# A change to a kernel

A Trainium2 kernel in Tile. Each change is traced through the code before it is run; then its result is given, and at the end why.

## The inputs

From the reference program:

~~~python
kernel_name = 'mk_gnn_resnorm_d1_gnn_128_8f17db'
def setup_inputs(seed: int = 0):
    np.random.seed(seed)
    _w = jnp.asarray
    def _rec_inputs():
        import jax
        import jax.numpy as jnp
        _gk = jax.random.key(seed)
        x = -0.0008691 + 1 * jax.random.normal(jax.random.fold_in(_gk, 1), (50000, 128), jnp.float32)
        _s = jax.random.randint(jax.random.fold_in(_gk, 2), (800000,), 0, 50000, jnp.int32)
        _d = jax.random.randint(jax.random.fold_in(_gk, 3), (800000,), 0, 50000, jnp.int32)
        _loop = jnp.arange(50000, dtype=jnp.int32)
        src = jnp.concatenate([_s, _d, _loop])
        dst = jnp.concatenate([_d, _s, _loop])
        _o = jnp.argsort(dst, stable=True)
        src = src[_o]
        dst = dst[_o]
        edge_type_2 = jax.random.randint(jax.random.fold_in(_gk, 12), (1650000,), 0, 2, jnp.int32)
        return x, src, dst, edge_type_2
    x, src, dst, edge_type_2 = _rec_inputs()
    def _L0_gnn_setup():
        import jax, jax.numpy as jnp
        import numpy as np
        IN_DIM = 128
        OUT_DIM = 128
        N_NODES = 10000
        N_EDGES = 640000
        key = jax.random.key(seed)
        ks = jax.random.split(key, 9)
        X = jax.random.normal(ks[0], (N_NODES, IN_DIM), dtype=jnp.float32)
        edge_index = jax.random.randint(ks[1], (2, N_EDGES), 0, N_NODES, dtype=jnp.int64)
        edge_types = jax.random.randint(ks[2], (N_EDGES,), 0, 2, dtype=jnp.int64)
        s = 1.0 / np.sqrt(IN_DIM)
        W_data = jax.random.uniform(ks[3], (OUT_DIM, IN_DIM), minval=-s, maxval=s, dtype=jnp.float32)
        b_data = jax.random.uniform(ks[4], (OUT_DIM,), minval=-s, maxval=s, dtype=jnp.float32)
        W_control = jax.random.uniform(ks[5], (OUT_DIM, IN_DIM), minval=-s, maxval=s, dtype=jnp.float32)
        b_control = jax.random.uniform(ks[6], (OUT_DIM,), minval=-s, maxval=s, dtype=jnp.float32)
        W_self = jax.random.uniform(ks[7], (OUT_DIM, IN_DIM), minval=-s, maxval=s, dtype=jnp.float32)
        b_self = jax.random.uniform(ks[8], (OUT_DIM,), minval=-s, maxval=s, dtype=jnp.float32)
        return {'X': X, 'edge_index': edge_index, 'edge_types': edge_types, 'W_data': W_data, 'b_data': b_data, 'W_control': W_control, 'b_control': b_control, 'W_self': W_self, 'b_self': b_self}
    _L0_gnn_all = _L0_gnn_setup()
    _L0_gnn_in = {k: v for k, v in _L0_gnn_all.items() if k in ('W_data', 'b_data', 'W_control', 'b_control', 'W_self', 'b_self', )}
    del _L0_gnn_all
    return {
        "x": x,
        "src": src,
        "dst": dst,
        "edge_type_2": edge_type_2,
        "L0_gnn_W_data": _L0_gnn_in["W_data"],
        "L0_gnn_b_data": _L0_gnn_in["b_data"],
        "L0_gnn_W_control": _L0_gnn_in["W_control"],
        "L0_gnn_b_control": _L0_gnn_in["b_control"],
        "L0_gnn_W_self": _L0_gnn_in["W_self"],
        "L0_gnn_b_self": _L0_gnn_in["b_self"],
    }
~~~

## The kernel

This version passes the check below. Parts that the changes do not touch are left out, as marked.

~~~python
import numpy as np
from contextlib import ExitStack
import concourse.bacc as bacc
import concourse.bass as bass
import concourse.tile as tile
from concourse import mybir
from concourse._compat import with_exitstack
from concourse.bass_utils import run_bass_kernel_spmd
from concourse.masks import make_identity
F32 = mybir.dt.float32
BF16 = mybir.dt.bfloat16
U8 = mybir.dt.uint8
I32 = mybir.dt.int32
AF = mybir.ActivationFunctionType
ALU = mybir.AluOpType
AX = mybir.AxisListType
SP = mybir.EngineType.SP
ACT = mybir.EngineType.Activation
DVE = mybir.EngineType.DVE
N = 50000
D = 128
ROW = 4 * D
E = 1650000
P = 128
EPS = 1e-5
CH = 128
DST_PAD = 65536
R = 14
W = 64
Q = 2
PASS = 7
B = 124
C = R * Q
F = 53
LATE = 10
FX = LATE + F
R1 = R + 1
H = R + 1
C1 = Q * R1
SIZES = [P] * R
SIZE = sum(SIZES)
CE = Q * SIZE
S = 80
LOAD = 28
BE = CE + Q * (F + S)
NBLK = 2 + (E + LATE - CE) // BE
REST = E + LATE - CE - (NBLK - 2) * BE
REST_ROWS = [min(n, max(0, REST - q * SIZE - sum(SIZES[:r]))) for q in range(Q) for r, n in enumerate(SIZES)]
RCH = sum(n > 0 for n in REST_ROWS)
assert len(SIZES) == R and sum(REST_ROWS) == REST
GB = 10
GROUPS = -(-NBLK // GB)
GC = GB * C1
AHEAD = 2
SLOTS = 5
FAR = 4
ALONE = 2 * (FAR + 1)
RAHEAD = 5
LOOP = 2048.0
COLS = 256
LANE = 32
STACK = 2 * LANE + GB
U = 35
CPP = -(-(-(-E // CH) + U) // P)
NCH = CPP * P
EPAD = NCH * CH
BIG = 16384.0
NB = 125
BLOCKS = N // NB
G = 8
BGROUPS = BLOCKS // G
QB = -(-BLOCKS // P)
assert NB * BLOCKS == N and G * BGROUPS == BLOCKS and (QB * P) % G == 0 and NCH < BIG
TBL = GROUPS * GB
GS = GB * Q
PAD = 16
SPAN = 8
WIDE = SPAN * B
WG = -(-NBLK // SPAN)
CLAMPED = "it was clamped to this"
def plain(b):
    return b == 0 or b >= NBLK - 1
def row_bcast(ap, n=P):
    return bass.AP(tensor=ap.tensor, offset=ap.offset, ap=[[0, n], *ap.ap])
def straight(ctx, tc, c, x, x_t, edges_t, edges_f, edges_1, dst_first, first_p, out):
    nc = tc.nc
    keep = ctx.enter_context(tc.tile_pool(name="keep", bufs=1))
    keep_ps = ctx.enter_context(tc.tile_pool(name="keep_ps", bufs=1, space=bass.MemoryType.PSUM))
    eds = ctx.enter_context(tc.tile_pool(name="eds", bufs=2))
    ohp = ctx.enter_context(tc.tile_pool(name="ohp", bufs=AHEAD + 1))
    gat = ctx.enter_context(tc.tile_pool(name="gat", bufs=SLOTS))
    one = ctx.enter_context(tc.tile_pool(name="one", bufs=ALONE))
    fil = ctx.enter_context(tc.tile_pool(name="fil", bufs=2))
    stp = ctx.enter_context(tc.tile_pool(name="stp", bufs=3))
    ps = ctx.enter_context(tc.tile_pool(name="ps", bufs=2, space=bass.MemoryType.PSUM))
    ps_r = ctx.enter_context(tc.tile_pool(name="ps_r", bufs=1, space=bass.MemoryType.PSUM))
    ps_l = ctx.enter_context(tc.tile_pool(name="ps_l", bufs=1, space=bass.MemoryType.PSUM))
    ps_o = ctx.enter_context(tc.tile_pool(name="ps_o", bufs=1, space=bass.MemoryType.PSUM))
    ctx.enter_context(tc.manual_schedule())
    idx0 = keep.tile([P, C1], I32, name="idx0")
    nc.sync.dma_start(idx0, edges_t[:, :C1])
    num = keep.tile([P, 2 * W], F32, name="num")
    nc.gpsimd.iota(num, pattern=[[1, 2 * W]], base=0, channel_multiplier=0,
                   allow_small_or_imprecise_dtypes=True)
    FILL = Q * FX + C1
    small = keep_ps.tile([P, 2 * W + FX + 2 * FILL + 2], F32, name="small")
    num_ps, rank_no_ps = small[:, :2 * W], small[:, 2 * W:2 * W + FX]
    lists = [small[:, 2 * W + FX + i * FILL:][:, :FILL] for i in range(2)]
    sums_at = [small[:Q * FX, 2 * W + FX + 2 * FILL + i:][:, :1] for i in range(2)]
    ones_b = keep.tile([P, P], BF16, name="ones_b")
    nc.vector.memset(ones_b, 1.0)
    below = keep.tile([P, P], BF16, name="below")
    nc.gpsimd.affine_select(out=below, in_=ones_b, pattern=[[1, P]], compare_op=ALU.is_gt, fill=0.0,
                            base=0, channel_multiplier=-1)
    nc.vector.tensor_copy(num_ps, num)
    rank_no = keep.tile([P, FX], F32, name="rank_no")
    nc.vector.tensor_scalar(rank_no, num[:, :FX], -LOOP - LATE, None, op0=ALU.add)
    nc.vector.tensor_copy(rank_no_ps, rank_no)
    node_no = keep.tile([Q * FX, 2 * P], F32, name="node_no")
    nc.gpsimd.iota(node_no, pattern=[[1, 2 * P]], base=1, channel_multiplier=0,
                   allow_small_or_imprecise_dtypes=True)
    to_row = keep.tile([P, 2, P], BF16, name="to_row")
    nc.vector.memset(to_row, 0.0)
    for t in range(2):
        nc.vector.memset(to_row[:, t, t:t + 1], 1.0)
    bias = keep.tile([3, D], F32, name="bias")
    for i, b in enumerate((c["b_data"], c["b_ctrl"], c["b_self"])):
        nc.scalar.dma_start(bias[i:i + 1, :], row_bcast(b, 1))
    own_w = keep.tile([P, 2 * D], F32, name="own_w")
    nc.vector.tensor_copy(own_w[:, :D], c["wselfT"])
    nc.vector.tensor_copy(own_w[:, D:], c["ident"])
    ones_f = keep.tile([P, 1], F32, name="ones_f")
    nc.vector.memset(ones_f, 1.0)
    runs = keep.tile([P, 4, PAD + GS + 1], F32, name="runs")
    nc.vector.memset(runs, 0.0)
    fills_f = keep.tile([P, 1], F32, name="fills_f")
    nc.vector.memset(fills_f, float(F))
    last_f = keep.tile([P, 1], F32, name="last_f")
    nc.vector.memset(last_f, float(COLS - 1))
    row_of = keep.tile([STACK, GB], BF16, name="row_of")
    nc.vector.memset(row_of, 0.0)
    for m in range(3):
        nc.vector.tensor_scalar(row_of[m * LANE:m * LANE + GB, :], c["ident"][:GB, :GB], float(COLS ** m), None, op0=ALU.mult)
    loads = {}
    col_g, rk_g, stay_g, cb_g, vp_g, late_g = {}, {}, {}, {}, {}, {}
    stats = keep.tile([P, 2, 2, GROUPS], F32, name="stats")
    nc.vector.memset(stats, 0.0)
    most = keep.tile([P, GROUPS], F32, name="most")
    one_g, off_g = {}, {}
    def offsets(g):
        off = eds.tile([GB * Q, S], I32, name="off")
        nc.vector.tensor_scalar(off, one_g.pop(g), float(ROW), float((N - 1) * ROW), op0=ALU.mult, op1=ALU.min)
        off_g[g] = off
    def load_edges(g):
        t = eds.tile([P, 3, GB, C1], I32, name="sdt", bufs=1)
        nc.sync.dma_start(t.rearrange("p m b c -> p (m b c)"), edges_t[:, g * 3 * GC:(g + 1) * 3 * GC])
        f = eds.tile([GB, 3, Q * FX], I32, name="sdt_f", bufs=1)
        nc.sync.dma_start(f.rearrange("b m f -> b (m f)"), edges_f[g * GB:(g + 1) * GB, :])
        one = eds.tile([GB * Q, S], I32, name="sd1", bufs=1)
        nc.sync.dma_start(one, edges_1[g * GB * Q:(g + 1) * GB * Q, :])
        one_g[g] = one
        loads[g] = {n: t[:, m] for m, n in enumerate("sdt")} | {n + "f": f[:, m] for m, n in enumerate("sdt")}
    load_edges(0)
    BL = TBL
    first_i = keep.tile([P, BL, Q], I32, name="first_i")
    nc.sync.dma_start(first_i.rearrange("p b q -> p (b q)"), row_bcast(dst_first))
    base = keep.tile([P, BL, 1], F32, name="base")
    nc.vector.tensor_scalar(base, first_i[:, :, 0:1], 0.0, float(N - B), op0=ALU.max, op1=ALU.min)
    nc.vector.memset(base[:, 0:1, :], 0.0)
    nc.vector.memset(base[:, NBLK - 1:, :], float(N - B))
    before = keep.tile([P, BL, 1], F32, name="before")
    nc.vector.tensor_scalar(before, base, -1.0, None, op0=ALU.add)
    begin = keep.tile([P, BL, Q], F32, name="begin")
    nc.vector.tensor_tensor(begin, first_i, base.to_broadcast([P, BL, Q]), op=ALU.subtract)
    nc.vector.tensor_scalar(begin, begin, 0.0, float(B - W), op0=ALU.max, op1=ALU.min)
    two_p = keep.tile([GB, 2, Q * GROUPS], I32, name="two_p")
    nc.sync.dma_start(two_p, first_p.rearrange("b (m g) -> b m g", m=2))
    base_p = keep.tile([GB, Q * GROUPS], F32, name="base_p")
    nc.vector.tensor_scalar(base_p, two_p[:, 1, :], 0.0, float(N - B), op0=ALU.max, op1=ALU.min)
    begin_p = keep.tile([GB, Q * GROUPS], F32, name="begin_p")
    nc.vector.tensor_tensor(begin_p, two_p[:, 0, :], base_p, op=ALU.subtract)
    nc.vector.tensor_scalar(begin_p, begin_p, 0.0, float(B - W), op0=ALU.max, op1=ALU.min)
    nc.vector.tensor_tensor(begin_p, begin_p, base_p, op=ALU.add)
    nc.vector.tensor_tensor(begin, begin, base.to_broadcast([P, BL, Q]), op=ALU.add)
    wide = keep.tile([1, WG, SPAN], F32, name="wide")
    bases_f = keep.tile([1, WG * SPAN], F32, name="bases_f")
    first_of_span = bases_f.rearrange("o (w s) -> o w s", s=SPAN)
    within = keep.tile([1, WG, SPAN], F32, name="within")
    at_i = keep.tile([1, WG * SPAN, 4], I32, name="at_i")
    base_i = keep.tile([1, WG, 2 * SPAN], I32, name="base_i")
    shift = keep.tile([1, NBLK], F32, name="shift")
    def block_numbers():
        nc.vector.memset(bases_f, float(N - B))
        nc.vector.tensor_copy(bases_f[:, :NBLK], base[0:1, :NBLK, 0])
        nc.vector.tensor_scalar(wide, first_of_span[:, :, 0:1].to_broadcast([1, WG, SPAN]), float(N - WIDE), None, op0=ALU.min)
# ... lines 196 to 204 left out
    RING = 3
    sums = [keep.tile([P, 3, 2 * B], F32, name=f"sums{i}") for i in range(RING)]
    def clear_sums():
        for t in sums:
            nc.vector.memset(t, 0.0)
            nc.vector.memset(t[0:3, 2, :], 1.0)
            nc.vector.memset(t[0:2, 2, :], 0.0)
    def columns_of(d, t, first, name):
        nz = eds.tile(list(d.shape), F32, name="nz" + name, bufs=1)
        one = ones_f[:d.shape[0], :, None] if len(d.shape) == 3 else ones_f[:d.shape[0], :]
        nc.vector.scalar_tensor_tensor(nz, t, 0.0, one.to_broadcast(list(d.shape)), op0=ALU.not_equal, op1=ALU.mult)
        rel = eds.tile(list(d.shape), F32, name="rel" + name, bufs=1)
        for r, a, f in first(rel, d):
            nc.vector.tensor_tensor(r, a, f, op=ALU.subtract)
        col = eds.tile(list(d.shape), F32, name="col" + name, bufs=1 if name else 2)
        nc.vector.scalar_tensor_tensor(col, nz, float(W), rel, op0=ALU.mult, op1=ALU.add)
        return col, rel, nz
    def check(d, rel, at, name):
        chk = eds.tile(list(d.shape), F32, name="chk" + name, bufs=1)
        nc.vector.scalar_tensor_tensor(chk, d, float(DST_PAD), rel, op0=ALU.is_lt, op1=ALU.mult)
        axes = AX.XY if len(d.shape) == 3 else AX.X
        nc.vector.tensor_reduce(at[0], chk, axes, ALU.min)
        nc.vector.tensor_reduce(at[1], chk, axes, ALU.max)
    def packed(src, col):
        lim = eds.tile(list(col.shape), F32, name="lim", bufs=1)
        nc.vector.scalar_tensor_tensor(lim, col, 0.0, last_f[:, :, None].to_broadcast(list(col.shape)),
                                       op0=ALU.max, op1=ALU.min)
        v = eds.tile(list(col.shape), F32, name="v")
        nc.vector.scalar_tensor_tensor(v, src, float(COLS), lim, op0=ALU.mult, op1=ALU.add)
        return v
    def columns(g):
        for _ in column_steps(g):
            pass
    def column_steps(g):
# ... lines 239 to 242 left out
        def first_of(rel, d):
            yield (rel.rearrange(steps, r=R1), d.rearrange(steps, r=R1),
                   first[:, :, :, None].to_broadcast([P, GB, Q, R1]))
        def first_of_f(rel, d):
            each = "b (q f) -> b q f"
            yield (rel.rearrange(each, f=FX), d.rearrange(each, f=FX),
                   begin_p.rearrange("b (q g) -> b q g", q=Q)[:, :, g:g + 1].to_broadcast([GB, Q, FX]))
        h = eds.tile([P, GB, Q, H], BF16, name="h_loop", bufs=1)
# ... lines 251 to 256 left out
        rank = ps_r.tile([P, GB * Q, H], F32, name="rank")
# ... lines 258 to 262 left out
        col_f, rel_f, _ = columns_of(a["df"], a["tf"], first_of_f, "_f")
        check(a["df"], rel_f, [stats[:GB, 1, m, g:g + 1] for m in range(2)], "_f")
        v = packed(a["s"], col)
        v_f = eds.tile([STACK, Q * FX], BF16, name="v_f")
        nc.vector.memset(v_f, 0.0)
        hi = eds.tile([GB, Q * FX], I32, name="hi", bufs=1)
        nc.vector.tensor_single_scalar(hi, a["sf"], COLS.bit_length() - 1, op=ALU.logical_shift_right)
        low = eds.tile([GB, Q * FX], F32, name="low", bufs=1)
# ... lines 271 to 277 left out
        cb = eds.tile([P, GB, C1], F32, name="cb")
        nc.vector.scalar_tensor_tensor(cb, nz, float(P), a["d"], op0=ALU.mult, op1=ALU.add)
        nc.vector.tensor_tensor(cb, cb, before[:, g * GB:(g + 1) * GB, :].to_broadcast([P, GB, C1]), op=ALU.subtract)
        rk = eds.tile([P, GB, C1], F32, name="rk")
        of_step = rk.rearrange("p b (q r) -> p (b q) r", r=R1)
        nc.vector.scalar_tensor_tensor(of_step, hs_[:, :, :R1], -LOOP, rank[:, :, :R1], op0=ALU.mult, op1=ALU.add)
        at = Q if g == 0 else 0
        n = (min((g + 1) * GB, NBLK - 1) - g * GB) * Q
        up, low = runs[:, :2], runs[:, 2:]
        nc.vector.scalar_tensor_tensor(up[:, 0, PAD + 1:], rank[:, :, R], -1.0, fills_f.to_broadcast([P, GS]),
                                       op0=ALU.mult, op1=ALU.add)
        if g == 0:
            nc.vector.memset(up[:, 0, PAD:PAD + 1 + at], 0.0)
        else:
            nc.vector.tensor_tensor(up[:, 0, PAD:PAD + 1], late_g[g - 1][:, GS:], late_g[g - 1][:, GS:], op=ALU.max)
        by, i = 1, 0
        while by <= GS:
            nc.vector.tensor_tensor(up[:, 1 - i, PAD:], up[:, i, PAD:], up[:, i, PAD - by:PAD + GS + 1 - by], op=ALU.add)
            by, i = 2 * by, 1 - i
        total = up[:, i, PAD:]
        yield
        least, by, i = up[:, i, :], 1, 0
        while by <= GS:
            nc.vector.tensor_tensor(low[:, i, PAD:], least[:, PAD:], least[:, PAD - by:PAD + GS + 1 - by], op=ALU.min)
            least, by, i = low[:, i, :], 2 * by, 1 - i
        late = eds.tile([P, GS + 1], F32, name="late")
        nc.vector.tensor_tensor(late, total, least[:, PAD:], op=ALU.subtract)
        late_g[g] = late
        if n > at:
            nc.vector.tensor_reduce(most[:, g:g + 1], late[:, at + 1:n + 1], AX.X, ALU.max)
        else:
            nc.vector.memset(most[:, g:g + 1], 0.0)
        nc.vector.tensor_tensor(of_step, of_step, late[:, :GS, None].to_broadcast([P, GS, R1]), op=ALU.subtract)
        stay = eds.tile([P, GB, C1], F32, name="stay")
        nc.vector.scalar_tensor_tensor(stay, rk, F - LOOP, v, op0=ALU.is_ge, op1=ALU.mult)
        col_g[g], rk_g[g], stay_g[g], cb_g[g], vp_g[g] = col, rk, stay, cb, v_f
        if g == GROUPS - 1:
            idxs[NBLK - 1] = a["s"][:, NBLK - 1 - g * GB, :]
    def spread(b):
        if plain(b):
            return
        g, i = divmod(b, GB)
        vf = lists[b % 2][:, :Q * FX]
        nc.tensor.matmul(vf, row_of[:, i:i + 1].to_broadcast([STACK, P]), vp_g[g], start=True, stop=True)
    def fill(b):
        if plain(b):
            return
        g, i = divmod(b, GB)
        two = lists[b % 2]
        vf, cb = two[:, :Q * FX], two[:, Q * FX:]
        nc.vector.tensor_copy(cb, cb_g[g][:, i, :])
        m = fil.tile([P, C1, FX], F32, name="m", bufs=1)
        nc.vector.tensor_tensor(m, rk_g[g][:, i, :, None].to_broadcast([P, C1, FX]),
                                rank_no_ps[:, None, :].to_broadcast([P, C1, FX]), op=ALU.is_equal)
        new = fil.tile([P, C1, FX], F32, name="new", bufs=1)
        nc.vector.tensor_tensor(new.rearrange("p (q r) f -> p q r f", r=R1), m.rearrange("p (q r) f -> p q r f", r=R1),
                                vf.rearrange("p (q f) -> p q f", f=FX)[:, :, None, :].to_broadcast([P, Q, R1, FX]),
                                op=ALU.mult)
        v = fil.tile([P, C1], F32, name="v_new")
        nc.vector.tensor_reduce(v, new, AX.X, ALU.add)
        vi = fil.tile([P, C1], I32, name="vi")
        nc.vector.tensor_tensor(vi, v, stay_g[g][:, i, :], op=ALU.add)
        idx = fil.tile([P, C1], I32, name="idx", bufs=RAHEAD + 2)
        nc.vector.tensor_single_scalar(idx, vi, COLS.bit_length() - 1, op=ALU.logical_shift_right)
        nc.vector.scalar_tensor_tensor(col_g[g][:, i, :], idx, -float(COLS), vi, op0=ALU.mult, op1=ALU.add)
        idxs[b] = idx
        old = fil.tile([P, C1, FX], F32, name="new", bufs=1)
        nc.vector.tensor_tensor(old, m, cb[:, :, None].to_broadcast([P, C1, FX]), op=ALU.mult)
        by = fil.tile([P, Q, FX], BF16, name="by")
        with nc.allow_low_precision(reason="whole numbers below 256, one of them not 0"):
            nc.vector.tensor_reduce(by, old.rearrange("p (q r) f -> p q f r", r=R1), AX.X, ALU.add)
        bys[b] = by
    def left_out_columns(b):
        if not plain(b):
            pc = sums_at[b % 2]
            nc.tensor.matmul(pc, bys.pop(b).rearrange("p q f -> p (q f)"), ones_b[:, 0:1], start=True, stop=True)
            pcs[b] = pc
    def left_out_matrix(b):
        if not plain(b):
            z = fil.tile([Q * FX, 2, P], BF16, name="z", bufs=RAHEAD + 1)
            at = fil.tile([Q * FX, 1], F32, name="at")
            nc.vector.tensor_copy(at, pcs.pop(b))
            nc.vector.tensor_scalar(z.rearrange("p t n -> p (t n)"), node_no, at, None, op0=ALU.is_equal)
            zs[b] = z
    def left_out_numbers(b):
        if not plain(b):
            z = zs.pop(b)
            pl = ps_l.tile([P, 3, P], F32, name="pl")
            nc.tensor.matmul(pl[:, :2, :].rearrange("p t n -> p (t n)"), ones_b[:Q * FX, :],
                             z.rearrange("p t n -> p (t n)"), start=True, stop=True)
            for t in range(2):
                nc.tensor.matmul(pl[:, 2, :], to_row[:Q * FX, t, :], z[:, t, :], start=t == 0, stop=t == 1)
            pls[b] = pl
    def left_out_rows(b):
        if not plain(b):
            rows = pls[b][:, :2, :B]
            nc.vector.tensor_tensor(rows, rows, xTs[b][:, None, :].to_broadcast([P, 2, B]), op=ALU.mult)
    def chunks_of(b, q):
        n = RCH if b == NBLK - 1 else C if b < NBLK else 0
        return range(q * R, max(q * R, min((q + 1) * R, n)))
    def column(k):
        return k // R * R1 + k % R
    def steps_of(b):
        return [q for q in range(Q) if len(chunks_of(b, q))]
    def passes_of(b):
        of = 2 if b == NBLK - 1 else PASS
        for p in range(C // of):
            q = p * of // R
            yield q, [k for k in chunks_of(b, q) if k // of == p]
    idxs = {0: idx0}
    bys, pcs, zs, pls, bases = {}, {}, {}, {}, {}
    ys, ohs, cnts, accs, xTs, pos, hs, mvs, sds, os_ = {}, {}, {}, {}, {}, {}, {}, {}, {}, {}
    x_t_bytes = x_t.bitcast(U8)
    out_bytes = out.rearrange("n d -> (n d)").bitcast(U8)
    wides, places = {}, {}
    def window(b):
        if b % SPAN:
            return
        n = min(SPAN, NBLK - b)
        w = b // SPAN
        _, regs = nc.values_load_multi_w_load_instructions(
            base_i[0:1, w, :1 + n], engines=[SP], min_val=0, max_val=(N - B) * ROW,
            skip_runtime_bounds_check_because=CLAMPED)
        for i in range(n):
            bases[b + i] = regs[1 + i]
        at = nc.s_assert_within(regs[0], 0, (N - WIDE) * 4, skip_runtime_bounds_check_because=CLAMPED)
        xw = stp.tile([P, WIDE], F32, name="xw")
        nc.sync.dma_start(xw.bitcast(U8), x_t_bytes[:, bass.ds(at, 4 * WIDE)])
        wides[w] = xw
    def positions(b):
        _, regs = nc.values_load_multi_w_load_instructions(
            at_i[0:1, b, :], engines=[DVE], min_val=0, max_val=WIDE - B, skip_runtime_bounds_check_because=CLAMPED)
        tops = [B - W] * Q + [B, WIDE - B]
        places[b] = [nc.s_assert_within(r, 0, top, skip_runtime_bounds_check_because=CLAMPED)
                     for r, top in zip(regs, tops)]
        xT = stp.tile([P, B], F32, name="xT", bufs=5)
        nc.vector.tensor_copy(xT, wides[b // SPAN][:, bass.ds(places[b][3], B)])
        xTs[b] = xT
    def onehot(b):
        g, i = divmod(b, GB)
        oh = ohp.tile([P, C1, 2 * W], F32, name="oh")
        nc.vector.tensor_tensor(oh, col_g[g][:, i, :, None].to_broadcast([P, C1, 2 * W]),
                                num_ps[:, None, :].to_broadcast([P, C1, 2 * W]), op=ALU.is_equal)
        ohs[b] = oh
    def counts(b):
        cnt = ohp.tile([P, Q, 2 * W], BF16, name="cnt")
        with nc.allow_low_precision(reason="whole numbers up to R1"):
            nc.vector.tensor_reduce(cnt, ohs[b].rearrange("p (q r) w -> p q w r", r=R1), AX.X, ALU.add)
        cnts[b] = cnt
    landed = [tc.alloc_semaphore(f"landed{i}") for i in range(SLOTS)]
    seen = [0] * SLOTS
    pass_no = [0]
    x_rows = x.bitcast(U8)
    def gathers(b, ks):
        i = pass_no[0] % SLOTS
        pass_no[0] += 1
        y = gat.tile([P, R, D], F32, name="y")
        for k in ks:
            r = REST_ROWS[k] if b == NBLK - 1 else SIZES[k % R]
            copy = nc.gpsimd.indirect_dma_start(
                out=y[:r, k % R, :].bitcast(U8), out_offset=None, in_=x_rows,
                in_offset=bass.IndirectOffsetOnAxis(ap=idxs[b][:r, column(k):column(k) + 1], axis=0))
            copy.then_inc(landed[i], 16)
            tc.no_tile_sem_insts.add(copy.ins.name)
            tc.add_to_no_dep_group(f"rows{b}_{ks[0]}", copy.ins)
        seen[i] += 16 * len(ks)
        wait = nc.tensor.wait_ge(landed[i], seen[i])
        tc.declare_fence(wait.ins, group=f"rows{b}_{ks[0]}")
        return y
    x_bytes = x.rearrange("n d -> (n d)").bitcast(U8)
    alone = [tc.alloc_semaphore(f"alone{i}") for i in range(ALONE)]
    got = [0] * ALONE
    alone_no = [0]
    singles = {}
    def single_rows(b):
        if plain(b):
            return
        g, i = divmod(b, GB)
        for q in range(Q):
            j = alone_no[0] % ALONE
            alone_no[0] += 1
            y = one.tile([S, D], F32, name="y1")
            for s0 in range(0, S, LOAD):
                n = min(LOAD, S - s0)
                at = i * Q + q
                _, regs = nc.values_load_multi_w_load_instructions(
                    off_g[g][at:at + 1, s0:s0 + n], engines=[ACT if q else SP], min_val=0, max_val=(N - 1) * ROW,
                    skip_runtime_bounds_check_because=CLAMPED)
                for k, r in enumerate(regs):
                    r = nc.s_assert_within(r, 0, (N - 1) * ROW, skip_runtime_bounds_check_because=CLAMPED)
                    copy = (nc.scalar if q else nc.sync).dma_start(y[s0 + k:s0 + k + 1, :].bitcast(U8),
                                               x_bytes[bass.ds(r, ROW)].rearrange("(p e) -> p e", e=ROW))
                    copy.then_inc(alone[j], 16)
                    tc.no_tile_sem_insts.add(copy.ins.name)
                    tc.add_to_no_dep_group(f"single{b}_{q}", copy.ins)
            got[j] += 16 * S
            singles[b, q] = y, alone[j], got[j]
    def products(b, q, ks):
        of_step = chunks_of(b, q)
        if b == NBLK - 1:
            ys[b, q] = gathers(b, ks)
        elif ks[0] == of_step[0]:
            ys[b, q] = gathers(b, of_step)
        y = ys[b, q]
        if ks[0] == 0:
            accs[b] = ps.tile([P, Q, 3, W], F32, name="acc")
        acc = accs[b][:, q]
        for k in ks:
            r = REST_ROWS[k] if b == NBLK - 1 else SIZES[k % R]
            nc.tensor.matmul(acc[:, :2, :].rearrange("p t w -> p (t w)"), y[:r, k % R, :], ohs[b][:r, column(k), :],
                             start=k == of_step[0], stop=k == of_step[-1] and plain(b))
        if ks[-1] == of_step[-1] and not plain(b):
            y, landed_1, n = singles.pop((b, q))
            wait = nc.tensor.wait_ge(landed_1, n)
            tc.declare_fence(wait.ins, group=f"single{b}_{q}")
            nc.tensor.matmul(acc[:, :2, :].rearrange("p t w -> p (t w)"), y, ohs[b][:S, q * R1 + R, :], start=False, stop=True)
        if ks[-1] == of_step[-1] and q == steps_of(b)[-1]:
            for t in range(2):
                nc.tensor.matmul(accs[b][:, :q + 1, 2, :], to_row[:, t, :], cnts[b][:, :q + 1, t * W:(t + 1) * W],
                                 start=t == 0, stop=t == 1)
    def add(b, q):
        part = sums[b % RING][:, :, bass.ds(places[b][q], W)]
        nc.vector.tensor_tensor(part, accs[b][:, q], part, op=ALU.add)
    def add_all(b):
        for q in steps_of(b):
            add(b, q)
        accs.pop(b)
    def begin_sums(b):
        part = sums[b % RING][:, :, :B]
        if b == 0:
            return
        old = sums[(b - 1) % RING][:, :, bass.ds(places[b][2], B)]
        if plain(b):
            nc.vector.tensor_copy(part, old)
        else:
            nc.vector.tensor_tensor(part, pls.pop(b)[:, :, :B], old, op=ALU.add)
    def own_part(b):
        both = ps_o.tile([B, 2, D], F32, name="po")
        nc.tensor.matmul(both.rearrange("b t d -> b (t d)"), xTs.pop(b), own_w, start=True, stop=False)
        pos[b] = both
    def layer(b):
        if b not in pos:
            own_part(b)
        a = sums[b % RING]
        po = pos[b][:, 0, :]
        nc.tensor.matmul(po, a[0:3, 2, :B], bias, start=False, stop=False)
        for t in range(2):
            nc.tensor.matmul(po, a[:, t, :B], c["wmsgT"][:, t * D:(t + 1) * D], start=False, stop=t == 1)
    def moments(b):
        h = stp.tile([B, D], F32, name="h", bufs=4)
        po = pos.pop(b)
        nc.vector.tensor_copy(h, po[:, 1, :])
        nc.vector.scalar_tensor_tensor(h, po[:, 0, :], 0.0, h, op0=ALU.max, op1=ALU.add)
        st = stp.tile([B, 6], F32, name="st")
        nc.vector.bn_stats(st, h)
        bs = together(b)
        if b == bs[0]:
            mvs[b] = stp.tile([B, 2, 2], F32, name="mv")
        mv = mvs[bs[0]][:, b - bs[0], :]
        nc.vector.bn_aggr(mv, st)
        hs[b] = h
    def together(b):
        return range(b, b + 1) if b == NBLK - 1 else range(b // 2 * 2, min(b // 2 * 2 + 2, NBLK - 1))
    def pair(b):
        return together(b) if b == together(b)[-1] else ()
    def root(bs):
        sd = stp.tile([B, 2], F32, name="sd")
        nc.scalar.activation(sd[:, :len(bs)], mvs[bs[0]][:, :len(bs), 1], AF.Sqrt, bias=c["eps"][:B, :])
        sds[bs[0]] = sd
    def store(bs):
        mv = mvs.pop(bs[0])
        rstd = stp.tile([B, 2], F32, name="rstd")
        nc.vector.reciprocal(rstd[:, :len(bs)], sds.pop(bs[0])[:, :len(bs)])
        for i, b in enumerate(bs):
            o = stp.tile([B, D], F32, name="o", bufs=8)
            nc.vector.tensor_scalar(o, hs.pop(b), mv[:, i, 0:1], rstd[:, i:i + 1], op0=ALU.subtract, op1=ALU.mult)
            os_[b] = o
    def store_rows(b):
        rows = out_bytes[bass.ds(bases.pop(b), B * ROW)].rearrange("(p e) -> p e", e=ROW)
        nc.sync.dma_start(rows, os_.pop(b).bitcast(U8))
    def find_bad():
        ones = keep.tile([P, 1], F32, name="ones")
        nc.vector.memset(ones, 1.0)
        mm = keep.tile([P, 2], F32, name="mm")
        nc.vector.tensor_reduce(mm[:, 0:1], stats[:, :, 0, :], AX.XY, ALU.min)
        nc.vector.tensor_reduce(mm[:, 1:2], stats[:, :, 1, :], AX.XY, ALU.max)
        bad = keep.tile([P, 3], F32, name="bad")
        latest = keep.tile([P, 1], F32, name="latest")
        nc.vector.tensor_reduce(latest, most, AX.X, ALU.max)
        nc.vector.tensor_scalar(bad[:, 2:3], latest, float(LATE), None, op0=ALU.is_gt)
        nc.vector.tensor_scalar(bad[:, 0:1], mm[:, 0:1], 0.0, None, op0=ALU.is_lt)
        nc.vector.tensor_scalar(bad[:, 1:2], mm[:, 1:2], float(W), None, op0=ALU.is_ge)
        gap = keep.tile([1, 5], F32, name="gap")
        nc.vector.tensor_reduce(gap[:, 3:4], within.rearrange("o w s -> o (w s)")[:, :NBLK], AX.X, ALU.min)
        nc.vector.tensor_reduce(gap[:, 4:5], within.rearrange("o w s -> o (w s)")[:, :NBLK], AX.X, ALU.max)
        nc.vector.tensor_scalar(gap[:, 3:4], gap[:, 3:4], 0.0, None, op0=ALU.is_lt)
        nc.vector.tensor_scalar(gap[:, 4:5], gap[:, 4:5], float(WIDE - B), None, op0=ALU.is_gt)
        nc.vector.tensor_reduce(gap[:, 0:1], shift, AX.X, ALU.min)
        nc.vector.tensor_reduce(gap[:, 1:2], shift, AX.X, ALU.max)
        nc.vector.tensor_scalar(gap[:, 0:1], gap[:, 0:1], 0.0, None, op0=ALU.is_lt)
        nc.vector.tensor_scalar(gap[:, 1:2], gap[:, 1:2], float(B), None, op0=ALU.is_gt)
        pb = ps_o.tile([B, 2, D], F32, name="po")[:, 0, :]
        nc.tensor.matmul(pb[:3, 0:1], bad, ones, start=True, stop=True)
        both = keep.tile([3, 1], F32, name="both")
        nc.vector.tensor_copy(both, pb[:3, 0:1])
        pc = ps_o.tile([B, 2, D], F32, name="po")[:, 0, :]
        nc.tensor.matmul(pc[:1, 0:1], both, ones[:3, 0:1], start=True, stop=True)
        nc.vector.tensor_copy(gap[:, 2:3], pc[:1, 0:1])
        total = keep.tile([1, 1], F32, name="total")
        nc.vector.tensor_reduce(total, gap, AX.X, ALU.add)
        nc.vector.tensor_copy(c["bad"], total)
    columns(0)
    spread(1)
    fill(1)
    block_numbers()
    window(0)
    onehot(0)
    counts(0)
    left_out_columns(1)
    left_out_matrix(1)
    positions(0)
    clear_sums()
    spread(2)
    fill(2)
    for b in range(1, AHEAD):
        onehot(b)
        counts(b)
    for b in range(1, FAR):
        single_rows(b)
    made, fresh = 2, [2]
    ready = []
    for b in range(NBLK):
        if b == NBLK - 2:
# ... lines 611 to 623 left out
        if i == GB - 3 and g + 2 < GROUPS:
            load_edges(g + 2)
        due, fresh = fresh, range(made + 1, min(b + RAHEAD, made + (2 if b > GB // 2 else 1), NBLK - 1) + 1)
        made += len(fresh)
        for f in fresh:
# ... lines 629 to 649 left out
        for q, (step, ks) in enumerate(passes_of(b)):
# ... lines 651 to 676 left out
            if q == 3 and b > 0 and pair(b - 1):
                root(pair(b - 1))
            if q == 3 and len(ready) > (0 if b % 2 else 2):
                store_rows(ready.pop(0))
    b = NBLK - 1
# ... lines 682 to 687 left out
def general(ctx, tc, c, x, src, dst, etype, out):
    nc = tc.nc
    ident, eps, wmsgT, wselfT = c["ident"], c["eps"], c["wmsgT"], c["wselfT"]
    const = ctx.enter_context(tc.tile_pool(name="gen", bufs=1))
    dram = ctx.enter_context(tc.tile_pool(name="dram", bufs=1, space=bass.MemoryType.DRAM))
    table = dram.tile([N, 2 * D], F32, name="table")
    cext = dram.tile([2, NCH], F32, name="cext")
    bounds = dram.tile([2, QB * P], I32, name="bounds")
    node = const.tile([P, NB], F32, name="node")
    nc.gpsimd.iota(node, pattern=[[1, NB]], base=0, channel_multiplier=0,
                   allow_small_or_imprecise_dtypes=True)
    base = const.tile([P, BLOCKS], F32, name="base")
    nc.gpsimd.iota(base, pattern=[[NB, BLOCKS]], base=0, channel_multiplier=0,
                   allow_small_or_imprecise_dtypes=True)
    bmsg = const.tile([P, 2, D], F32, name="bmsg")
    bself = const.tile([P, D], F32, name="bself")
    nc.sync.dma_start(bmsg[:, 0, :], row_bcast(c["b_data"]))
    nc.sync.dma_start(bmsg[:, 1, :], row_bcast(c["b_ctrl"]))
    nc.sync.dma_start(bself, row_bcast(c["b_self"]))
    first_t = const.tile([1, QB * P], I32, name="first_t")
    last_t = const.tile([1, QB * P], I32, name="last_t")
    most_t = const.tile([1, QB * P // G], I32, name="most_t")
    with tc.tile_pool(name="tab", bufs=2) as tab, \
            tc.tile_pool(name="rng", bufs=2) as rng, \
            tc.tile_pool(name="rng1", bufs=1) as rng1, \
            tc.tile_pool(name="tab_ps", bufs=2, space=bass.MemoryType.PSUM) as tab_ps:
        cmm = rng1.tile([P, 2, CPP], F32, name="cmm")
        dst_c = dst.rearrange("(p c e) -> p c e", p=P, e=CH)
        PART = 26
        for c0 in range(0, CPP, PART):
            c1 = min(c0 + PART, CPP)
            d_sb = rng.tile([P, PART, CH], I32, name="d_sb")
# ... lines 720 to 723 left out
        lo = rng1.tile([P, QB], F32, name="lo")
        hi = rng1.tile([P, QB], F32, name="hi")
        nc.gpsimd.iota(lo, pattern=[[P * NB, QB]], base=0, channel_multiplier=NB,
                       allow_small_or_imprecise_dtypes=True)
        nc.vector.tensor_scalar(hi, lo, float(NB), None, op0=ALU.add)
        PIECES = 8
        W = NCH // PIECES
        part_f = rng1.tile([P, QB, PIECES], F32, name="part_f")
        part_l = rng1.tile([P, QB, PIECES], F32, name="part_l")
        for i in range(PIECES):
            ext = rng.tile([P, 2, W], F32, name="ext")
            for m in range(2):
                nc.scalar.dma_start(ext[:, m, :], row_bcast(cext[m, i * W:(i + 1) * W]))
            num_f = rng.tile([P, W], F32, name="num_f")
            nc.gpsimd.iota(num_f, pattern=[[1, W]], base=i * W - int(BIG), channel_multiplier=0,
                           allow_small_or_imprecise_dtypes=True)
            num_l = rng.tile([P, W], F32, name="num_l")
            nc.gpsimd.iota(num_l, pattern=[[1, W]], base=i * W + 1, channel_multiplier=0,
                           allow_small_or_imprecise_dtypes=True)
            for q in range(QB):
                s_f = rng.tile([P, W], F32, name="s_f")
# ... lines 745 to 747 left out
                s_l = rng.tile([P, W], F32, name="s_l")
# ... lines 749 to 751 left out
        fl = rng1.tile([P, 2, QB], F32, name="fl")
        nc.vector.tensor_reduce(fl[:, 0, :], part_f, AX.X, ALU.min)
        nc.vector.tensor_reduce(fl[:, 1, :], part_l, AX.X, ALU.max)
        fl_i = rng1.tile([P, 2, QB], I32, name="fl_i")
# ... lines 756 to 762 left out
        span = rng1.tile([1, QB * P], F32, name="span")
        nc.vector.tensor_tensor(span, last_t, first_t, op=ALU.subtract)
        nc.vector.tensor_reduce(most_t, span.rearrange("o (g j) -> o g j", j=G), AX.X, ALU.max)
        J = 10
        rows = P * J
        def messages(x_sb, y_sb, np_, js):
            for j0 in range(0, js, 2):
                n = min(2, js - j0)
                pt = tab_ps.tile([P, 2, P], F32, name="pt")
                for j in range(n):
                    nc.tensor.transpose(pt[:, j, :np_], x_sb[:np_, j0 + j, :], ident[:np_, :np_])
                xT = tab.tile([P, 2, P], F32, name="xT")
                nc.scalar.copy(xT[:, :n, :np_], pt[:, :n, :np_])
                py = tab_ps.tile([P, 2, 2 * D], F32, name="py")
# ... lines 777 to 780 left out
        for r0 in range(0, N, rows):
            n = min(rows, N - r0)
            np_, js = (P, J) if n == rows else (n, 1)
            assert np_ <= P
            x_sb = tab.tile([P, J, D], F32, name="x_sb")
            nc.sync.dma_start(x_sb[:np_, :js, :],
                              x[r0:r0 + n, :].rearrange("(p j) d -> p j d", j=js))
            y_sb = tab.tile([P, J, 2 * D], F32, name="y_sb")
            messages(x_sb, y_sb, np_, js)
            nc.sync.dma_start(table[r0:r0 + n, :].rearrange("(p j) d -> p j d", j=js),
                              y_sb[:np_, :js, :])
    table_rows = table.rearrange("n (t d) -> (n t) d", t=2)
    grp = ctx.enter_context(tc.tile_pool(name="grp", bufs=2))
    idxp = ctx.enter_context(tc.tile_pool(name="idxp", bufs=G))
    ohp = ctx.enter_context(tc.tile_pool(name="ohp", bufs=2))
    gat = ctx.enter_context(tc.tile_pool(name="gat", bufs=2 * U))
    ps = ctx.enter_context(tc.tile_pool(name="ps", bufs=2, space=bass.MemoryType.PSUM))
    ps_t = ctx.enter_context(tc.tile_pool(name="ps_t", bufs=2, space=bass.MemoryType.PSUM))
    CHUNK_OK = "the search for it gives no other number"
    def unit(first, lo_col, acc_ps, started):
        def load(ap, name):
            t = idxp.tile([P, U], I32, name=name)
            nc.sync.dma_start(t, ap[bass.ds(first * CH, U * CH)].rearrange("(p k) -> p k", k=U))
            return t
        s, t, d = load(src, "s"), load(etype, "t"), load(dst, "d")
        ctl = idxp.tile([P, U], F32, name="ctl")
        nc.vector.tensor_scalar(ctl, t, 0.0, None, op0=ALU.not_equal)
        idx = idxp.tile([P, U], I32, name="idx")
        nc.vector.scalar_tensor_tensor(idx, s, 2.0, ctl, op0=ALU.mult, op1=ALU.add)
        rel = idxp.tile([P, U], F32, name="rel")
        nc.vector.tensor_scalar(rel, d, lo_col, None, op0=ALU.subtract)
        oh = ohp.tile([P, U, NB], F32, name="oh")
        nc.vector.tensor_tensor(oh, rel[:, :, None].to_broadcast([P, U, NB]),
                                node[:, None, :].to_broadcast([P, U, NB]), op=ALU.is_equal)
        for k in range(U):
            y = gat.tile([P, D], F32, name="y")
            nc.gpsimd.indirect_dma_start(
                out=y, out_offset=None, in_=table_rows,
                in_offset=bass.IndirectOffsetOnAxis(ap=idx[:, k:k + 1], axis=0))
            nc.tensor.matmul(acc_ps, oh[:, k, :], y, start=not started and k == 0, stop=k == U - 1)
    with tc.For_i(0, BGROUPS, 1) as g:
        x_g = grp.tile([NB, G, D], F32, name="x_g")
        nc.scalar.dma_start(x_g, x[bass.ds(g * (G * NB), G * NB), :].rearrange("(j p) d -> p j d", p=NB))
        lo_g = grp.tile([P, G], F32, name="lo_g")
        nc.vector.tensor_copy(lo_g, base[:, bass.ds(g * G, G)])
        acc = grp.tile([NB, G, D], F32, name="acc")
        for j in range(G):
            first = nc.values_load(first_t[0:1, bass.ds(g * G + j, 1)], engines=[SP], min_val=0,
                                   max_val=NCH - U, skip_runtime_bounds_check_because=CHUNK_OK)
            px = ps_t.tile([P, NB], F32, name="px")
            nc.tensor.transpose(px, x_g[:, j, :], ident[:NB, :NB])
            xT_b = grp.tile([P, NB], F32, name="xT_b")
            nc.scalar.copy(xT_b, px)
            pa = ps.tile([NB, D], F32, name="pa")
# ... lines 835 to 839 left out
        with tc.If(most > U):
            with tc.For_i(0, G, 1) as j:
                lo_j = grp.tile([P, 1], F32, name="lo_j")
# ... lines 843 to 848 left out
                with tc.For_i(f + U, e, U) as c:
                    pr = ps.tile([NB, D], F32, name="pr")
# ... lines 851 to 854 left out
        h = grp.tile([NB, G, D], F32, name="h")
        nc.vector.scalar_tensor_tensor(h, acc, 0.0, x_g, op0=ALU.max, op1=ALU.add)
        mv = grp.tile([NB, G, 2], F32, name="mv")
        for j in range(G):
            st = grp.tile([NB, 6], F32, name="st")
            nc.vector.bn_stats(st, h[:, j, :])
            nc.vector.bn_aggr(mv[:, j, :], st)
        sd = grp.tile([NB, G], F32, name="sd")
        nc.scalar.activation(sd, mv[:, :, 1], AF.Sqrt, bias=eps[:NB, :])
        rstd = grp.tile([NB, G], F32, name="rstd")
        nc.vector.reciprocal(rstd, sd)
        o = grp.tile([NB, G, D], F32, name="o")
        for j in range(G):
            nc.vector.tensor_scalar(o[:, j, :], h[:, j, :], mv[:, j, 0:1], rstd[:, j:j + 1],
                                    op0=ALU.subtract, op1=ALU.mult)
        nc.sync.dma_start(out[bass.ds(g * (G * NB), G * NB), :].rearrange("(j p) d -> p j d", p=NB), o)
@with_exitstack
def gnn_resnorm(
# ... lines 873 to 891 left out
):
    nc = tc.nc
    const = ctx.enter_context(tc.tile_pool(name="const", bufs=1))
    ident = const.tile([P, P], F32, name="ident")
    make_identity(nc, ident)
    eps = const.tile([P, 1], F32, name="eps")
    nc.vector.memset(eps, EPS)
    wmsgT = const.tile([P, 2 * D], F32, name="wmsgT")
    wselfT = const.tile([P, D], F32, name="wselfT")
    w_all = const.tile([P, 3, D], F32, name="w_all")
    with tc.tile_pool(name="wts_ps", bufs=3, space=bass.MemoryType.PSUM) as wts_ps:
        for i, (w, o) in enumerate(((w_data, wmsgT[:, :D]), (w_ctrl, wmsgT[:, D:]), (w_self, wselfT))):
            w_sb = w_all[:, i, :]
            nc.scalar.dma_start(w_sb, w)
            pw = wts_ps.tile([P, D], F32, name="pw")
            nc.tensor.transpose(pw, w_sb, ident)
            nc.scalar.copy(o, pw)
    bad = const.tile([1, 1], I32, name="bad")
# ... lines 910 to 918 left out
_FLOATS = ["x", "L0_gnn_W_data", "L0_gnn_b_data", "L0_gnn_W_control", "L0_gnn_b_control",
           "L0_gnn_W_self", "L0_gnn_b_self"]
def kernel(**inputs):
# ... lines 922 to 956 left out
    ap = {k: nc.dram_tensor(f"in_{k}", a.shape, mybir.dt.from_np(a.dtype), kind="ExternalInput").ap()
          for k, a in arrays.items()}
    out = nc.dram_tensor("out_0", (N, D), F32, kind="ExternalOutput").ap()
# ... lines 960 to 967 left out
~~~

## The check

Each version is built for the chip and then run in the instruction-level simulator with its race detector on. The run must end, and the outputs must be finite and agree with the reference within bounds. A version can fail by a data race, a semaphore race, a deadlock, NaN or inf, wrong values, a read of memory that it has not written, or a refusal by the build. The simulator fills memory that was never written with NaN and refuses most reads of bytes that still belong to an earlier tile. Tile gives a tile its slot at its first write; tiles of one tag take their slots in the order in which the code first writes them, while other ready work may be reordered; a deadlock over slots is found when the kernel is built.

## Change 1, to the kernel above

~~~diff
--- before.py
+++ after.py
@@ -55,6 +55,7 @@
 SLOTS = 5
 FAR = 4
 ALONE = 2 * (FAR + 1)
+LAG = 1
 RAHEAD = 5
 LOOP = 2048.0
 COLS = 256
@@ -428,11 +429,17 @@
     seen = [0] * SLOTS
     pass_no = [0]
     x_rows = x.bitcast(U8)
+    def pace(b, k):
+        q = k % Q
+        if (b + LAG, q) in singles:
+            _, landed_1, n = singles[b + LAG, q]
+            nc.gpsimd.wait_ge(landed_1, n - 16 * (S - S * k // C))
     def gathers(b, ks):
         i = pass_no[0] % SLOTS
         pass_no[0] += 1
         y = gat.tile([P, R, D], F32, name="y")
         for k in ks:
+            pace(b, k)
             r = REST_ROWS[k] if b == NBLK - 1 else SIZES[k % R]
             copy = nc.gpsimd.indirect_dma_start(
                 out=y[:r, k % R, :].bitcast(U8), out_offset=None, in_=x_rows,
~~~

### Trace

1. The diff, hunk by hunk.
   - Hunk 1 adds the constant `LAG = 1`.
   - Hunk 2 adds `pace(b, k)`. It reads `singles[b + LAG, q]` with `q = k % Q` and puts `nc.gpsimd.wait_ge` on one of the ten `alone` semaphores.
   - Hunk 2 also calls `pace(b, k)` before each indirect DMA in `gathers`. No tile, tag, PSUM bank or shape changes.

2. Names and key lifetime. `singles` is assigned after the `def gathers` text but in the same function and before the first `products` call, so the closure resolves. `single_rows` stores `singles[b, q] = y, alone[j], got[j]`, and `products` pops only its own block. The first calls, `for b in range(1, FAR)`, fill blocks 1 to 3, so `gathers(0, ...)` finds block 1. With BE = 3584 + 2*133 = 3850, NBLK = 2 + 1646426 // 3850 = 429. Block 428 is plain, so `gathers(427, ...)` finds no key and skips, as does `gathers(428, ...)`. There is no KeyError and no read of a popped entry.

3. Wait values. Block 1 takes j = 0 and j = 1, each with n = 16*80 = 1280. C = 28.
   - k = 0: q = 0, value 1280 - 1280 = 0, trivially met.
   - k = 1: q = 1, 80*1 // 28 = 2, value 32 on `alone[1]`.
   - k = 2: q = 0, 160 // 28 = 5, value 80 on `alone[0]`.
   - k = 14: 40 copies, value 640 on `alone[0]`.
   - k = 27: 2160 // 28 = 77, value 1232 on `alone[1]`.
   
   Every wait except k = 0 falls strictly inside a batch of 80 increments; none is the full count.

4. Can a wait never be met? `gathers(b)` now depends on the single rows of block b + 1. Their slots come from `ALONE` = 10, two per block, so block b + 1 reuses those of block b - 4. These are released by the tensor matmul of block b - 4, which precedes block b. For b = 10, block 11 has j = 20 % 10 = 0, last used by block 6. The prologue issues three blocks ahead. The loop's `single_rows` calls sit in left-out lines, though the `FAR` distance and ten slots fit issue before these gathers. Earlier stores on SP concern older blocks. No cycle appears in the printed lines.

5. Can a later batch's increments confuse the wait? Block b + 6 reuses the semaphore of block b + 1. Its copies need the slot freed by block b + 1's matmul. That comes after the tensor wait on `landed` for block b, which needs the paced gathers complete. The Pool waits are therefore over before the next batch begins. The k = 0 value of a later use equals the previous batch's full total. The tensor engine waited on that total before the slot was freed. Both ends of a batch are ordered.

6. Inside a batch, which increments meet the value? The 80 copies all do `copy.then_inc(alone[j], 16)`, issued from SP for q = 0 or ACT for q = 1, with nothing waiting between them. The DMA page of the Trainium skill states that completion is not FIFO per issuing engine, and that an HWDGE DMA on few engines has the remaining increments written at once by the sequencer. It warns that DMAs in flight sharing one semaphore fill each other's counts. Value 32 on `alone[1]` can thus be reached by copies 0 and 1, by 0 and 5, or by partial counts of several. The original only waits with `wait_ge(landed_1, n)`, the sum of all 80, which has one meaning. The new waits have many, and no printed line orders the increments.

7. Does the ambiguity harm data? The gathers write `y` of tag "y" and read `idxs`, neither guarded by `alone`. The single-row tile is still read only after the full tensor wait. Values stay unchanged under any timing, so NaN, wrong values and a data race find no path. The ambiguous wait itself is still a semaphore race by the check's terms, provided its detector does not treat one queue's completions as ordered.

8. Legality. A semaphore wait on the Pool queue is an ordinary sequencer instruction, and value 0 is harmless. The wait has no fence, and it needs none for data. Its place between gathers rests on `tc.manual_schedule()`.

9. Weighing. Deadlock and data faults close by steps 4, 5 and 7. What remains is the partial-count wait, first met at `gathers(0, ...)`, k = 1, value 32 of 1280, with unordered increments. The forecast is a semaphore race. Doubt remains over whether same-queue completions are modelled as ordered.

Verdict before the run: it fails with a semaphore race (chance of passing: 27 in 100).

### Result

The version failed with a semaphore race.

~~~text
SemaphoreRace: Pool (I-2346) waits for semaphore $106 alone1 >= 32, which can be met by Activation (I-678) (incremented it to 16), Activation (I-679) (incremented it to 32) and also by Activation (I-683) (incremented it to 96), Activation (I-684) (incremented it to 112): on hardware the wait may pass after either.
~~~

## Trying a fix

Steps 6 and 9 found this fault: Pool I-2346 waits for 32 of 1280 on `alone1`, which Activation I-678 and I-679 can meet, or I-683 and I-684. The repair waits for whole batches, here the only counts on `alone` naming fixed copies: step q awaits batch q.

~~~diff
--- before.py
+++ after.py
@@ -431,8 +431,8 @@
     x_rows = x.bitcast(U8)
     def pace(b, k):
-        q = k % Q
+        q = k // R
         if (b + LAG, q) in singles:
             _, landed_1, n = singles[b + LAG, q]
-            nc.gpsimd.wait_ge(landed_1, n - 16 * (S - S * k // C))
+            nc.gpsimd.wait_ge(landed_1, n)
     def gathers(b, ks):
         i = pass_no[0] % SLOTS
~~~

Each Pool wait now counts all 80 copies. The next batch on that semaphore starts only after the tensor wait for the same `n` and its matmul free the slot, so uncounted increments follow counted ones. Pacing becomes coarser, two stages per block. The new risk is a deadlock, since the full batch is demanded earlier; block b + 1 needs only slots of block b - 4, so this seems unlikely, though the loop's `single_rows` calls are left out. Chance of passing: 88 in 100.

The patched version passed the check.

The run confirms that whole-batch waits remove the semaphore race and bring no deadlock; the patched version was not run on a chip. The patch cures the fault but adds more order than the change asked. At block 0, k = 1 now needs all 80 copies of block 1, q = 0, where 2 of q = 1 were meant. The graded pace is given up, and after each step's first wait the other 13 are redundant.

## Why change 1 failed

The rule comes from the message: a wait must not be open to different increments. The DMA page of the Trainium skill gives the reason: completion is not FIFO per issuing engine, and DMAs in flight sharing a semaphore fill each other's counts.

Before the change, the only printed waits on `alone` were the tensor engine's, each for the full count, which needs every increment.

On a chip the early pass would only shift timing: the Pool wait guards no bytes, and the tensor engine still waits for the full count before reading `y1` (not run). So only the checker objects.

The trace in hindsight. The forecast was right, and steps 6 and 9 decided it. Recounted, 429 blocks, BE 3850, the values 32, 80, 640 and 1232, and the reuse from block 6 to block 11 hold. Step 4 rested partly on left-out loop lines. The build of the failing version found no deadlock over slots, but in the simulator the failing run stopped at block 0 and did not test it. The patched version asks for each full count earlier and still passes, which supports it in part: it asks for no copy of q = 1 before k = 14, where the change asked for some from k = 1. That pass also agrees with step 5: a wait for a full count is safe from the next batch's increments. Step 9's doubt is settled: for these Activation DMAs the checker does not treat same-queue completions as ordered. Step 7's claim that data stays intact was not contradicted, nor tested.

To carry over. When a new wait is put on a semaphore that several in-flight DMAs increment, check that every increment it does not count is ordered after the wait, or after the increments that it counts. Where nothing orders them, as here, a partial count has no single meaning, even if the copies come from one queue and the wait only paces; the full total of the batch has one.
